# A change to a kernel

A Trainium2 kernel in Tile for eight cores. Each change is traced through the code before it is run; then its result is given, and at the end why.

## The inputs

From the reference program:

~~~python
kernel_name = 'mk_early_fusion_d1_tok_img512_r4_20bc75'
~~~

The reference program's inputs, by name, type and shape, before any split over the cores:

~~~text
x: bfloat16 [128, 3, 224, 224]
txt: bfloat16 [128, 77, 128]
L0_tok_W: bfloat16 [128, 2352]
L0_tok_b: bfloat16 [128]
L0_tok_class_token: bfloat16 [1, 128]
L0_tok_pos_embed: bfloat16 [65, 128]
L0_attn_Wq: bfloat16 [128, 128]
L0_attn_Wk: bfloat16 [128, 128]
L0_attn_Wv: bfloat16 [128, 128]
L0_attn_Wr: bfloat16 [128, 128]
L0_attn_alpha: bfloat16 [128]
L0_attn_beta: bfloat16 [128]
L0_ffn_Wq: bfloat16 [1024, 128]
L0_ffn_bq: bfloat16 [1024]
L0_ffn_keys: bfloat16 [8, 2, 128, 64]
L0_ffn_w_down_embed: bfloat16 [16384, 128]
L0_ffn_w_up_embed: bfloat16 [16384, 128]
~~~

## The kernel

This version passes the check below. Parts that the changes do not touch are left out, as marked.

~~~python
from contextlib import ExitStack
import concourse.bass as bass
import concourse.tile as tile
from concourse import mybir
from concourse.masks import make_identity
DT = mybir.dt
AL = mybir.AluOpType
AF = mybir.ActivationFunctionType
AX = mybir.AxisListType
F32, BF = DT.float32, DT.bfloat16
NIMG = 16
SEQ = 142
NTOK = NIMG * SEQ
NT = 18
HALF = 71
def input_shard_spec():
    ax = ("core_a", "core_b", "hbm")
    return {"x": (ax, None, None, None), "txt": (ax, None, None)}
GATHER = (0, 2, 4, 6, 9, 11, 13, 15)
def tile_cols(t):
    if t < 16:
        return 512 * (t // 4) + t % 4, 4
    return NTOK - 256 + (t - 16), 2
# ... lines 24 to 30 stand in the diff
    __slots__ = ("eng", "cost", "fn", "prio", "lat", "deps", "outs", "ndep", "ready", "end", "bufs", "seq")
# ... lines 32 to 42 stand in the diff
            for x in lst:
                buf, key = x if isinstance(x, tuple) else (x, None)
                for p, pk, pw in buf.hist:
                    if p is not o and (wr or pw) and (pk is None or key is None or pk == key):
                        o.deps.add(p)
# ... lines 48 to 70 stand in the diff
                for o in lst:
                    st = max(free[e], o.ready)
                    ok = True
                    for b in o.bufs:
                        if b.t is not None:
                            continue
                        s = slots.setdefault(b.tag, [])
                        if len(s) >= b.cap:
                            old = s[len(s) - b.cap]
                            if old.left:
                                ok = False
                                break
                            st = max(st, old.end + self.XLAT)
                    if not ok:
                        continue
                    k = (st, o.prio, o.seq)
                    if pick is None or k < pick[0]:
# ... lines 88 to 90 left out
            if best is None:
                for e, lst in cand.items():
                    print(e, [(o.prio, o.fn.__qualname__, [(b.tag, [x.left for x in slots.get(b.tag, [])[-b.cap:]]) for b in o.bufs if b.t is None]) for o in lst][:6])
            assert best is not None, "schedule is stuck"
            st, o = best[0][0], best[1]
            cand[o.eng].remove(o)
            for b in o.bufs:
                if b.t is None:
                    slots[b.tag].append(b)
                    b.t = b.make()
            free[o.eng] = st + o.cost
            busy[o.eng] += o.cost
            o.end = st + o.cost + o.lat
            for b in o.bufs:
                b.left -= 1
                b.end = max(b.end, o.end)
            o.fn()
            for p in o.outs:
                p.ndep -= 1
# ... lines 110 to 117 stand in the diff
    out = outs[0].ap()
    out_flat = out.rearrange("b n d -> (b n) d")
    wcat = nc.dram_tensor("wcat", [16384, 256], BF)
    es = ExitStack()
# ... lines 122 to 135 stand in the diff
    id32 = ct([128, 128], F32, "id32")
    V.tensor_copy(out=id32[:], in_=ident[:])
    onesm = ct([128, 128], F32, "onesm")
    V.memset(onesm[:], 1.0 / 128.0)
    epst = ct([128, 1], F32, "epst")
    V.memset(epst[:], 1e-5)
    h2 = ct([128, NIMG, SEQ], F32, "h2")
    tpi = ct([128, NTOK], BF, "tpi")
    tlo = ct([128, NTOK], BF, "tlo")
    tb = ct([128, NTOK], BF, "tb")
# ... lines 146 to 154 left out
    V.tensor_copy(out=iota128[:], in_=iou[:])
    iota16d = ct([128, 16, 2], U16, "iota16d")
    G.iota(iota16d[:], pattern=[[1, 16], [0, 2]], base=0, channel_multiplier=0)
    wq2 = ct([128, 2, 128], BF, "wq2")
    wqlo = ct([128, 128], BF, "wqlo")
    wkb = ct([128, 2, 128], F32, "wkb")
    wvT = ct([128, 128], F32, "wvT")
    wr = ct([128, 128], BF, "wr")
    wms = []
    for i in range(2):
# ... lines 165 to 173 stand in the diff
    nc.scalar.dma_start(out=W[:], in_=ins["L0_tok_W"][:, :])
    xv = ins["x"].ap().rearrange("b c (g r) w -> c g b r w", r=28)
    xts = []
    for c in range(3):
        xt = ld.tile([128, 28, 224], BF, name="xt", bufs=3)
        for g in range(8):
            nc.sync.dma_start(out=xt[g * 16:(g + 1) * 16], in_=xv[c, g])
        xts.append(xt)
    small = ld.tile([67, 128], BF, name="small")
    nc.scalar.dma_start(out=small[0:65], in_=ins["L0_tok_pos_embed"][:, :])
    nc.scalar.dma_start(out=small[65:66], in_=ins["L0_tok_class_token"][:, :])
    nc.scalar.dma_start(out=small[66:67], in_=ins["L0_tok_b"].ap().unsqueeze(0))
    tx = ld.tile([77, NIMG, 128], BF, name="tx")
    nc.scalar.dma_start(out=tx[:], in_=ins["txt"].ap().rearrange("b t d -> t b d"))
    wqa = ld.tile([128, 128], BF, name="wqa")
# ... lines 189 to 191 left out
    wva = ld.tile([128, 128], BF, name="wva")
    nc.scalar.dma_start(out=wva[:], in_=ins["L0_attn_Wv"][:, :])
    nc.scalar.dma_start(out=wr[:], in_=ins["L0_attn_Wr"][:, :])
    ab = ld.tile([128, 2, 128], BF, name="ab")
    nc.scalar.dma_start(out=ab[:, 0], in_=ins["L0_attn_alpha"].ap().unsqueeze(0).broadcast_to([128, 128]))
    nc.scalar.dma_start(out=ab[:, 1], in_=ins["L0_attn_beta"].ap().unsqueeze(0).broadcast_to([128, 128]))
    keys = ld.tile([128, 8, 2, 64], BF, name="keys")
    nc.scalar.dma_start(out=keys[:], in_=ins["L0_ffn_keys"].ap().rearrange("h c e f -> e h c f"))
    wqf = ld.tile([128, 8, 128], BF, name="wqf")
    nc.scalar.dma_start(out=wqf[:], in_=ins["L0_ffn_Wq"].ap().rearrange("(h q) d -> q h d", q=128))
    bq = ld.tile([128, 8], BF, name="bq")
    nc.scalar.dma_start(out=bq[:], in_=ins["L0_ffn_bq"].ap().rearrange("(h q) -> q h", q=128))
    nc.sync.dma_start(out=wcat[:, 0:128], in_=ins["L0_ffn_w_down_embed"][:, :])
    nc.sync.dma_start(out=wcat[:, 128:256], in_=ins["L0_ffn_w_up_embed"][:, :])
    WT = ld.tile([112, 21, 128], BF, name="WT")
    for k0 in range(0, 21, 8):
        n = min(8, 21 - k0)
        pt = bank_b()
# ... lines 210 to 252 stand in the diff
    V.tensor_copy(out=wq2[:, 0], in_=wqal[:])
    V.tensor_copy(out=wq2[:, 1], in_=wqa[:])
    V.tensor_tensor(out=wqlo[:], in0=wqal[:], in1=wq2[:, 0], op=AL.subtract)
    V.tensor_copy(out=wkb[:, 1], in_=wka[:])
    V.scalar_tensor_tensor(out=wkb[:, 0], in0=ab[:, 1], scalar=sc, in1=wka[:], op0=AL.mult, op1=AL.mult)
    keyT = ld.tile([128, 8, 128], F32, name="keyT")
    pt = bank_b()
    for h in range(8):
        P.transpose(pt[:, h], keys[:, h].rearrange("e c f -> e (c f)"), ident[:])
    S.activation(keyT[:], pt[:], AF.Copy)
    gsum = ld.tile([128, 8], F32, name="gsum")
    V.reduce_sum(out=gsum[:], in_=wqf[:], axis=AX.X)
    gq8 = ld.tile([128, 8], F32, name="gq8")
    V.tensor_tensor(out=gq8[:], in0=bq[:], in1=gsum[:], op=AL.subtract)
    V.tensor_scalar(out=gq8[:], in0=gq8[:], scalar1=1.0 / 128.0, scalar2=None, op0=AL.mult)
    wqe = ld.tile([128, 8, 128], F32, name="wqe")
    V.tensor_tensor(out=wqe[:], in0=wqf[:], in1=gq8[:].unsqueeze(2).broadcast_to([128, 8, 128]), op=AL.add)
    for h4 in range(2):
        for c in range(2):
            pm = bank_f()
            for k in range(4):
                P.matmul(pm[:, k * 128:(k + 1) * 128], wqe[c * 64:(c + 1) * 64, h4 * 4 + k], keyT[c * 64:(c + 1) * 64, h4 * 4 + k], start=True, stop=True)
            pmv = pm[:].rearrange("p (h e) -> p h e", h=4)
            hi = Mhi[:].rearrange("p (h c e) -> p h c e", h=8, c=2)[:, h4 * 4:h4 * 4 + 4, c]
# ... lines 277 to 420 stand in the diff
    sch = Sched()
    op = sch.op
    def buf(pool, shape, dt, name, cap):
        return Buf(lambda: pool.tile(shape, dt, name=name, tag=name, bufs=cap), name, cap)
    def bank(shape=(128, 512), dt=F32, name="R"):
# ... lines 426 to 436 stand in the diff
        bs = buf(ff, [128, 8, 8], F32, "bs", 1)
        pos = buf(ff, [128, 8, 8], U16, "pos", 2)
        for k in range(4):
            ps = bank()
            def scores(k=k, ps=ps):
                ks = slice(k * 512, (k + 1) * 512)
# ... lines 443 to 449 stand in the diff
                    v = ps[:, i * 128:(i + 1) * 128]
                    V.max(out=mv[:, h, c], in_=v)
                    V.max_index(out=mi[:, h, c], in_max=mv[:, h, c], in_values=v)
            op("V", 1.7, top8, r=[ps], w=[(mv, k), (mi, k)], prio=pr)
        mi2 = buf(ff, [128, 128, 2], BF, "mi2", 1)
        E = buf(ff, [128, 16, 8, 8], BF, "E", 1)
        th = buf(ff, [128, 8, 8], F32, "th", 1)
        d = buf(ff, [128, 8, 8], F32, "d", 1)
        sel = buf(ff, [128, 3, 8, 8], BF, "sel", 2)
        op("S", 0.4, lambda: S.activation(mi2[:], mi[:].rearrange("p h c k -> p (h c k)").unsqueeze(2).broadcast_to([128, 128, 2]), AF.Copy), r=[mi], w=[mi2], prio=pr)
        op("V", 0.6, lambda: V.tensor_tensor(out=sums[:], in0=mv[:, :, 0].unsqueeze(3).broadcast_to([128, 8, 8, 8]), in1=mv[:, :, 1].unsqueeze(2).broadcast_to([128, 8, 8, 8]), op=AL.add), r=[mv], w=[sums], prio=pr)
        def second():
            for h in range(8):
                sv = sums[:, h].rearrange("p a b -> p (a b)")
                V.max(out=bs[:, h], in_=sv)
# ... lines 465 to 471 stand in the diff
            V.tensor_scalar(out=r12[:, :, 1], in0=pos[:], scalar1=7, scalar2=None, op0=AL.bitwise_and)
            V.tensor_tensor(out=E[:], in0=r12[:].rearrange("p h c k -> p (h c) k").unsqueeze(2).broadcast_to([128, 16, 8, 8]), in1=rconst[:].unsqueeze(1).broadcast_to([128, 16, 8, 8]), op=AL.is_equal)
        op("V", 0.9, split, r=[pos], w=[r12, E], prio=pr)
        def decode():
            Ev = E[:].rearrange("p a r (x y) -> p (a r) x y", y=2)
            V.tensor_tensor(out=Ev, in0=Ev, in1=mi2[:].unsqueeze(2).broadcast_to([128, 128, 4, 2]), op=AL.mult)
            V.tensor_tensor(out=E[:, :, 0:4], in0=E[:, :, 0:4], in1=E[:, :, 4:8], op=AL.add)
            V.tensor_tensor(out=E[:, :, 0:2], in0=E[:, :, 0:2], in1=E[:, :, 2:4], op=AL.add)
            V.tensor_tensor(out=sel[:, 0:2].rearrange("p c h k -> p h c k"), in0=E[:, :, 0].rearrange("p (h c) k -> p h c k", c=2), in1=E[:, :, 1].rearrange("p (h c) k -> p h c k", c=2), op=AL.add)
        op("V", 1.5, decode, r=[mi2], w=[E, (sel, 0)], prio=pr)
        den = buf(ff, [128, 8, 8], F32, "den", 1)
# ... lines 483 to 494 stand in the diff
            for i in range(3):
                for j in (slice(0, 64), slice(64, 128)):
                    P.transpose(pt[j, i], sel[j, i].rearrange("p h k -> p (h k)"), ident[j, j])
        op("P", 0.25, turn, r=[sel], w=[pt, hold], prio=pr)
        return pt
    def gather_tile(n, t, pr, after):
        cols = tcols(t)
        wm = wmB[n % 2]
        T3 = buf(ff, [128, 3, 64], BF, "T3", 2)
        eidx = buf(ff, [128, 64], DT.uint32, "eidx", 2)
        pt = topk(t, pr - TG + 15, T3, after)
        op("V", 0.2, lambda: V.tensor_copy(out=T3[:], in_=pt[:]), r=[pt], w=[T3], prio=pr - TG + 15)
        op("V", 0.15, lambda: V.scalar_tensor_tensor(out=eidx[:], in0=T3[:, 0], scalar=128.0, in1=T3[:, 1], op0=AL.mult, op1=AL.add), r=[T3], w=[eidx], prio=pr - TG + 15)
        def spread():
            V.tensor_copy(out=wm[0:64, :, 0], in_=T3[0:64, 2])
            V.tensor_copy(out=wm[64:128, :, 1], in_=T3[64:128, 2])
        op("V", 0.25, spread, r=[T3], w=[wm], prio=pr)
        gx = Buf(lambda: pf.tile([128, 2, 128], F32, name="gx", tag="gx", bufs=1), "gx", 1)
        vals = buf(ff, [128, 64, 2], BF, "vals", 2)
        gl = buf(ff, [128, 64, 2], F32, "gl", 2)
        tbv = tb[:, cols].rearrange("p (j a) -> p a j", j=2)
        first = None
        for q in range(8):
            p1 = pr + q * TG / 8
            qs = slice(q * 8, (q + 1) * 8)
            Gs = []
            for k in range(8):
                Gt = buf(ff, [128, 256], BF, "Gt", 20)
                def fetch(Gt=Gt, p=q * 8 + k):
                    G.indirect_dma_start(out=Gt[:], out_offset=None, in_=wcat[:, :], in_offset=bass.IndirectOffsetOnAxis(ap=eidx[:, p:p + 1], axis=0))
                o = op("G", 0.96, fetch, r=[eidx], w=[Gt], prio=p1, lat=2.2)
                first = first or o
                Gs.append(Gt)
            gt = bank((128, 8, 128), BF)
            gT = buf(ff, [128, 8, 128], BF, "gT", 2)
            def flip(gt=gt, Gs=Gs):
                for k in range(8):
                    P.transpose(gt[:, k], Gs[k][:, 0:128], ident[:])
            op("P", 0.45, flip, r=Gs, w=[gt], prio=p1)
            op("S", 0.92, lambda gt=gt, gT=gT: S.activation(gT[:], gt[:], AF.Copy), r=[gt], w=[gT], prio=p1)
            def down(q=q, gT=gT):
                xp = gx[:, 0].rearrange("p (a j) -> p a j", j=2)
                for k in range(8):
# ... lines 538 to 545 stand in the diff
                    p = q * 8 + k
                    P.matmul(ov_[:, p], Gs[k][:, 128:256], vals[:, p], start=True, stop=True)
            op("P", 0.3, up, r=[(vals, q)] + Gs, w=[(gx, 8 + q)], prio=p1)
        fT = buf(ff, [128, 128], BF, "fT", 2)
        p1 = pr + TG
        op("V", 0.2, lambda: V.tensor_tensor(out=fT[:], in0=gx[:, 1], in1=h2f[:, cols], op=AL.add), r=[gx], w=[fT], prio=p1)
        pt2 = bank((128, 128), BF)
        op("P", 0.06, lambda: P.transpose(pt2[:], fT[:], ident[:]), r=[fT], w=[pt2], prio=p1)
        op("V", 0.15, lambda: V.tensor_copy(out=fin[:, t], in_=pt2[:]), r=[pt2], w=[(finB, t)], prio=p1)
        return first
    def dense_tile(t, pr, after):
        cols = tcols(t)
        pq = pr - 25
        T3 = buf(fd, [128, 3, 64, 2], BF, "T3d", 2)
        i1u = buf(fd, [128, 3, 64, 2], U16, "i1u", 2)
        pt = topk(t, pq, T3, after)
# ... lines 562 to 571 left out
        for q in range(4):
            g = buf(fd, [128, 32, 128], BF, "Gc", 6)
            for b in range(8):
# ... lines 575 to 578 left out
                p1 = pr + (q * 8 + b) * 0.4
# ... lines 580 to 584 left out
        for c in range(4):
# ... lines 586 to 588 left out
            op("V", 0.33, lambda H=H, c=c: V.tensor_tensor(out=H[:], in0=iota16d[:].unsqueeze(1).broadcast_to([128, 16, 16, 2]), in1=i1u[:, 1, c * 16:(c + 1) * 16].unsqueeze(2).broadcast_to([128, 16, 16, 2]), op=AL.is_equal), r=[i1u], w=[H], prio=p0)
            for u in range(2):
                o0 = c * 16 + u * 8
                A = buf(fd, [128, 8, 128], BF, "A1h", 2)
                B = buf(fd, [128, 8, 128], BF, "B1h", 2)
                op("V", 0.6, lambda A=A, H=H, u=u, o0=o0: V.tensor_tensor(out=A[:].rearrange("p t (a x y) -> p t a x y", a=16, y=2), in0=H[:, u * 8:u * 8 + 8].unsqueeze(3).broadcast_to([128, 8, 16, 4, 2]), in1=L[:, o0:o0 + 8].unsqueeze(2).broadcast_to([128, 8, 16, 4, 2]), op=AL.mult), r=[H, L], w=[A], prio=p0 + u * 2)
                op("V", 0.6, lambda B=B, o0=o0: V.tensor_tensor(out=B[:].rearrange("p t (x y) -> p t x y", y=2), in0=iota128[:].rearrange("p (x y) -> p x y", y=2).unsqueeze(1).broadcast_to([128, 8, 64, 2]), in1=T3[:, 1, o0:o0 + 8].unsqueeze(2).broadcast_to([128, 8, 64, 2]), op=AL.is_equal), r=[T3], w=[B], prio=p0 + u * 2)
                for v in range(2):
                    for j in range(2):
# ... lines 598 to 602 left out
                        p1 = p0 + u * 2 + v
# ... lines 604 to 606 left out
            for q in range(4):
                def mul(q=q, c=c, psb=psb):
                    gv = Gc[q][:].rearrange("p i (j a) -> p i j a", j=2)[:, :, :, c * 16:(c + 1) * 16]
                    V.tensor_tensor(out=gv, in0=gv, in1=psb[:, q * 32:(q + 1) * 32], op=AL.mult)
                op("V", 0.6, mul, r=[psb], w=[Gc[q]], prio=p0 + 5)
        ac = Buf(lambda: pf.tile([128, 128], F32, name="ac", tag="ac", bufs=1), "ac", 1)
        p1 = pr + 35
        for q in range(4):
            for b in range(4):
                def upp(q=q, b=b):
                    if q == 0 and b == 0:
                        P.matmul(ac[:], h2f[:, cols], id32[:], start=True, stop=False)
                    for i in range(b * 8, b * 8 + 8):
                        P.matmul(ac[:], Gc[q][:, i], wup[:, q * 32 + i], start=False, stop=(q == 3 and i == 31))
                op("P", 0.45, upp, r=[Gc[q]], w=[ac], prio=p1)
        op("S", 0.2, lambda: S.activation(fin[:, t], ac[:], AF.Copy), r=[ac], w=[(finB, t)], prio=p1)
# ... lines 623 to 634 stand in the diff
    with tc.collective(replica_groups=[list(range(8))], shared_outs=[every[:, :, :]], sems=1) as cc:
        (recv,) = cc.sems
        inc = cc.remote_dma_broadcast_einops(every[:, :, :], fin[:].rearrange("p t d -> p (t d)"), remote_sem=recv, repeat="R p f -> S p R f")
        cc.wait_inc(recv, 16, acquire=[every[:, :, :]])
    ov = out_flat.rearrange("(r n) d -> r n d", r=8)
    for g in range(5):
        if g < 4:
# ... lines 642 to 647 left out
    es.close()
~~~

## The check

Each version is built for the chip and then run in the instruction-level simulator with its race detector on. The run must end, and the outputs must be finite and agree with the reference within bounds. A version can fail by a data race, a semaphore race, a deadlock, NaN or inf, wrong values, a read of memory that it has not written, or a refusal by the build. The simulator fills memory that was never written with NaN and refuses most reads of bytes that still belong to an earlier tile. Tile gives a tile its slot at its first write; tiles of one tag take their slots in the order in which the code first writes them, while other ready work may be reordered; a deadlock over slots is found when the kernel is built.

## Change 1, to the kernel above

~~~diff
--- before.py
+++ after.py
@@ -24,7 +24,7 @@
 class Buf:
     def __init__(self, make=None, tag=None, cap=None, tile=None):
         self.make, self.tag, self.cap, self.t = make, tag, cap, tile
-        self.hist, self.users, self.left, self.end = [], 0, 0, 0.0
+        self.hist, self.left, self.end = [], 0, 0.0
     def __getitem__(self, key):
         return self.t[key]
 class Op:
@@ -32,11 +32,14 @@
 class Sched:
     XLAT = 0.2
     def __init__(self):
-        self.ops = []
+        self.todo = self.nops = 0
+        self.ops, self.slots, self.cand, self.free, self.busy, self.span = [], {}, {}, {}, {}, 0.0
     def op(self, eng, cost, fn, r=(), w=(), prio=0.0, lat=0.0, after=()):
         o = Op()
         o.eng, o.cost, o.fn, o.prio, o.lat = eng, cost, fn, prio, lat
-        o.deps, o.outs, o.bufs, o.seq = set(), [], [], len(self.ops)
+        o.deps, o.outs, o.bufs, o.end = set(), [], [], None
+        self.nops += 1
+        o.seq = self.nops
         for a in after:
             o.deps.add(a)
         for lst, wr in ((r, False), (w, True)):
@@ -48,23 +51,27 @@
                 buf.hist.append((o, key, wr))
                 if buf not in o.bufs:
                     o.bufs.append(buf)
-                    buf.users += 1
         self.ops.append(o)
         return o
-    def run(self):
-        slots, cand, free = {}, {}, {}
-        for o in self.ops:
-            o.ndep, o.ready = len(o.deps), 0.0
-            for p in o.deps:
+    def run(self, until=None):
+        slots, cand, free, busy = self.slots, self.cand, self.free, self.busy
+        new, self.ops = self.ops, []
+        for o in new:
+            live = [p for p in o.deps if p.end is None]
+            o.ndep = len(live)
+            o.ready = max([p.end + (self.XLAT if p.eng != o.eng else 0.0) for p in o.deps if p.end is not None], default=0.0)
+            for p in live:
                 p.outs.append(o)
             for b in o.bufs:
-                b.left = b.users
+                b.left += 1
             free.setdefault(o.eng, 0.0)
+            busy.setdefault(o.eng, 0.0)
             cand.setdefault(o.eng, [])
-            if not o.deps:
+            if not live:
                 cand[o.eng].append(o)
-        todo, busy = len(self.ops), dict.fromkeys(free, 0.0)
-        while todo:
+        self.todo += len(new)
+        until = set(until) if until is not None else None
+        while self.todo and (until is None or until):
             best = None
             for e, lst in cand.items():
                 pick = None
@@ -110,8 +117,10 @@
                 p.ready = max(p.ready, o.end + (self.XLAT if p.eng != o.eng else 0.0))
                 if not p.ndep:
                     cand[p.eng].append(p)
-            todo -= 1
-        self.busy, self.span = busy, max(o.end for o in self.ops)
+            self.todo -= 1
+            self.span = max(self.span, o.end)
+            if until is not None:
+                until.discard(o)
 def kernel(tc, ins, outs):
     nc = tc.nc
     V, S, G, P = nc.vector, nc.scalar, nc.gpsimd, nc.tensor
@@ -122,14 +131,13 @@
     cst = es.enter_context(tc.sbuf_pool(name="cst", bufs=1))
     ff = es.enter_context(tc.sbuf_pool(name="ff", bufs=2))
     pf = es.enter_context(tc.psum_pool(name="pf", bufs=1))
-    pa_cm = tc.psum_pool(name="pa", bufs=1)
-    pa = pa_cm.__enter__()
+    pd = es.enter_context(tc.psum_pool(name="pd", bufs=1))
     def ct(shape, dt, name):
         return cst.tile(shape, dt, name=name)
     def bank_f(name="A"):
-        return pa.tile([128, 512], F32, name=name, tag="A", bufs=6)
+        return pd.tile([128, 512], F32, name=name, tag="R", bufs=6)
     def bank_b(name="Ab"):
-        return pa.tile([128, 8, 128], BF, name=name, tag="A", bufs=6)
+        return pd.tile([128, 8, 128], BF, name=name, tag="R", bufs=6)
     S.preload_act_table_set("natural_log_exp_and_others")
     ident = ct([128, 128], BF, "ident")
     make_identity(nc, ident[:])
@@ -165,9 +173,6 @@
         wm = ff.tile([128, 64, 2], BF, name=f"wm{i}", bufs=1)
         V.memset(wm[:], 0.0)
         wms.append(wm)
-    hh_cm = tc.sbuf_pool(name="hh", bufs=1)
-    hh = hh_cm.__enter__()
-    h0 = hh.tile([128, NIMG, SEQ], F32, name="h0")
     ld_cm = tc.sbuf_pool(name="ld", bufs=1)
     ld = ld_cm.__enter__()
     W = ld.tile([128, 2352], BF, name="W")
@@ -210,43 +215,6 @@
         for k in range(n):
             P.transpose(pt[:112, k], W[:, (k0 + k) * 112:(k0 + k + 1) * 112], ident[:])
         V.tensor_copy(out=WT[:, k0:k0 + n], in_=pt[:112, :n])
-    acc = [pf.tile([128, 512], F32, name="acc0", tag="gx"), pf.tile([128, 512], F32, name="acc1", tag="ac")]
-    for k in range(21):
-        c, q = k // 7, k % 7
-        if q == 0:
-            xg = ld.tile([128, 8, 784], BF, name="xg", bufs=2)
-            V.tensor_copy(out=xg[:].rearrange("p g (r w) -> p g r w", w=28), in_=xts[c][:].rearrange("p r (g w) -> p g r w", w=28))
-        pt = bank_b()
-        for gx in range(8):
-            P.transpose(pt[:112, gx], xg[:, gx, q * 112:(q + 1) * 112], ident[:])
-        XT = ld.tile([112, 8, 128], BF, name="XT", bufs=3)
-        if k % 2:
-            S.activation(XT[:], pt[:112], AF.Copy)
-        else:
-            V.tensor_copy(out=XT[:], in_=pt[:112])
-        for i in range(2):
-            P.matmul(acc[i][:], WT[:, k], XT[:, i * 4:(i + 1) * 4], start=(k == 0), stop=(k == 20))
-    pt = bank_b()
-    P.transpose(pt[:, 0, :67], small[:], ident[:67, :67])
-    P.transpose(pt[:, 1], wva[:], ident[:])
-    smT = ld.tile([128, 67], F32, name="smT")
-    V.tensor_copy(out=smT[:], in_=pt[:, 0, :67])
-    V.tensor_copy(out=wvT[:], in_=pt[:, 1])
-    cls = ld.tile([128, 1], F32, name="cls")
-    V.tensor_tensor(out=cls[:], in0=smT[:, 65:66], in1=smT[:, 0:1], op=AL.mult)
-    V.tensor_copy(out=h0[:, :, 0], in_=cls[:].broadcast_to([128, NIMG]))
-    for i0 in range(0, NIMG, 8):
-        pt = bank_b()
-        for i in range(8):
-            P.transpose(pt[:, i, :77], tx[:, i0 + i], ident[:77, :77])
-        S.activation(h0[:, i0:i0 + 8, 65:142], pt[:, :, :77], AF.Copy)
-    for gx in range(8):
-        V.scalar_tensor_tensor(
-            out=h0[:, :, 1 + gx:65:8].rearrange("p b g -> p g b"),
-            in0=acc[gx // 4][:, (gx % 4) * 128:(gx % 4 + 1) * 128].rearrange("p (g b) -> p g b", b=16),
-            scalar=smT[:, 66:67],
-            in1=smT[:, 1 + gx:65:8].unsqueeze(2).broadcast_to([128, 8, 16]),
-            op0=AL.add, op1=AL.mult)
     sc = 128.0 ** -0.5
     wqal = ld.tile([128, 128], F32, name="wqal")
     V.scalar_tensor_tensor(out=wqal[:], in0=ab[:, 0], scalar=sc, in1=wqa[:], op0=AL.mult, op1=AL.mult)
@@ -277,144 +245,50 @@
             lo = Mlo[:].rearrange("p (h c e) -> p h c e", h=8, c=2)[:, h4 * 4:h4 * 4 + 4, c]
             S.activation(hi, pmv, AF.Copy)
             V.tensor_tensor(out=lo, in0=pmv, in1=hi, op=AL.subtract)
+    acc = [pf.tile([128, 512], F32, name="acc0", tag="gx"), pf.tile([128, 512], F32, name="acc1", tag="ac")]
+    for k in range(21):
+        c, q = k // 7, k % 7
+        if q == 0:
+            xg = ld.tile([128, 8, 784], BF, name="xg", bufs=2)
+            V.tensor_copy(out=xg[:].rearrange("p g (r w) -> p g r w", w=28), in_=xts[c][:].rearrange("p r (g w) -> p g r w", w=28))
+        pt = bank_b()
+        for gx in range(8):
+            P.transpose(pt[:112, gx], xg[:, gx, q * 112:(q + 1) * 112], ident[:])
+        XT = ld.tile([112, 8, 128], BF, name="XT", bufs=3)
+        if k % 2:
+            S.activation(XT[:], pt[:112], AF.Copy)
+        else:
+            V.tensor_copy(out=XT[:], in_=pt[:112])
+        for i in range(2):
+            P.matmul(acc[i][:], WT[:, k], XT[:, i * 4:(i + 1) * 4], start=(k == 0), stop=(k == 20))
+    pt = bank_b()
+    P.transpose(pt[:, 0, :67], small[:], ident[:67, :67])
+    P.transpose(pt[:, 1], wva[:], ident[:])
+    smT = ld.tile([128, 67], F32, name="smT")
+    V.tensor_copy(out=smT[:], in_=pt[:, 0, :67])
+    V.tensor_copy(out=wvT[:], in_=pt[:, 1])
+    cls = ld.tile([128, 1], F32, name="cls")
+    V.tensor_tensor(out=cls[:], in0=smT[:, 65:66], in1=smT[:, 0:1], op=AL.mult)
+    V.tensor_copy(out=h2[:, :, 0], in_=cls[:].broadcast_to([128, NIMG]))
+    for i0 in range(0, NIMG, 8):
+        pt = bank_b()
+        for i in range(8):
+            P.transpose(pt[:, i, :77], tx[:, i0 + i], ident[:77, :77])
+        S.activation(h2[:, i0:i0 + 8, 65:142], pt[:, :, :77], AF.Copy)
+    for gx in range(8):
+        V.scalar_tensor_tensor(
+            out=h2[:, :, 1 + gx:65:8].rearrange("p b g -> p g b"),
+            in0=acc[gx // 4][:, (gx % 4) * 128:(gx % 4 + 1) * 128].rearrange("p (g b) -> p g b", b=16),
+            scalar=smT[:, 66:67],
+            in1=smT[:, 1 + gx:65:8].unsqueeze(2).broadcast_to([128, 8, 16]),
+            op0=AL.add, op1=AL.mult)
     ld_cm.__exit__(None, None, None)
-    fr_cm = tc.sbuf_pool(name="fr", bufs=2, reuse_waits="tile")
+    fr_cm = tc.sbuf_pool(name="fr", bufs=1, reuse_waits="tile")
+    wp = es.enter_context(tc.sbuf_pool(name="wp", bufs=1))
     fr = fr_cm.__enter__()
-    NP = 4
-    def layer_norm(srcs):
-        cs, ves, ys = [], [], []
-        for src in srcs:
-            pm = bank_f()
-            P.matmul(pm[:, :284], onesm[:], src, start=True, stop=True)
-            c = fr.tile([128, 284], F32, name="lnc", bufs=NP)
-            V.tensor_tensor(out=c[:], in0=src, in1=pm[:, :284], op=AL.subtract)
-            sq = fr.tile([128, 284], F32, name="lnsq")
-            S.activation(sq[:], c[:], AF.Square)
-            pv = bank_f()
-            P.matmul(pv[:, :284], onesm[:], sq[:], start=True, stop=True)
-            ve = fr.tile([128, 284], F32, name="lnve")
-            S.activation(ve[:], pv[:, :284], AF.Ln, bias=epst[:])
-            rs = fr.tile([128, 284], F32, name="lnrs")
-            S.activation(rs[:], ve[:], AF.Exp, scale=-0.5)
-            V.tensor_tensor(out=c[:], in0=c[:], in1=rs[:], op=AL.mult)
-            ys.append(c)
-        return ys
-    def softmax_prod(bank):
-        e = fr.tile([HALF, 2, 128], F32, name="sme", bufs=3)
-        m = fr.tile([HALF, 2], F32, name="smm", bufs=3)
-        s = fr.tile([HALF, 2], F32, name="sms", bufs=3)
-        qe = fr.tile([HALF, 2, 128], F32, name="smq", bufs=4)
-        bv = bank[:].rearrange("p (a t d) -> p a t d", a=2, t=2)
-        V.tensor_reduce(out=m[:], in_=bv[:HALF, :, 0], axis=AX.X, op=AL.max, negate=True)
-        for a in range(2):
-            S.activation(e[:, a], bv[:HALF, a, 0], AF.Exp, bias=m[:, a:a + 1], accum_out=s[:, a:a + 1])
-        V.tensor_tensor(out=qe[:], in0=bv[:HALF, :, 1], in1=e[:], op=AL.mult)
-        r = fr.tile([HALF, 2], F32, name="smr", bufs=4)
-        V.reciprocal(out=r[:], in_=s[:])
-        return qe, r
-    for sg in range(NIMG // 2 // NP):
-        prs = [sg * NP + i for i in range(NP)]
-        h0v = [h0[:, pr * 2:pr * 2 + 2].rearrange("p b n -> p (b n)") for pr in prs]
-        h2v = [h2[:, pr * 2:pr * 2 + 2].rearrange("p b n -> p (b n)") for pr in prs]
-        ys = layer_norm(h0v)
-        xhs, xls = [], []
-        for y in ys:
-            xh = fr.tile([128, 284], BF, name="xh", bufs=NP)
-            S.activation(xh[:], y[:], AF.Copy)
-            xl = fr.tile([128, 284], BF, name="xl", bufs=NP)
-            V.tensor_tensor(out=xl[:], in0=y[:], in1=xh[:], op=AL.subtract)
-            xhs.append(xh)
-            xls.append(xl)
-        wkhs, wkls = [], []
-        for i in range(NP):
-            xh, xl = xhs[i], xls[i]
-            sp = []
-            for b in range(2):
-                pb = bank_f()
-                for a in range(2):
-                    cs = slice(b * SEQ + a * HALF, b * SEQ + (a + 1) * HALF)
-                    o = pb[:HALF, a * 256:(a + 1) * 256]
-                    w2 = wq2[:].rearrange("p a d -> p (a d)")
-                    P.matmul(o, xh[:, cs], w2, start=True, stop=False)
-                    P.matmul(o[:, 0:128], xh[:, cs], wqlo[:], start=False, stop=False)
-                    P.matmul(o, xl[:, cs], w2, start=False, stop=True)
-                sp.append(softmax_prod(pb))
-            pg = bank_f()
-            for b in range(2):
-                qe, r = sp[b]
-                for a in range(2):
-                    P.matmul(pg[:, b * 128:(b + 1) * 128], r[:, a:a + 1].broadcast_to([HALF, 128]), qe[:, a], start=(a == 0), stop=(a == 1))
-            wk2 = fr.tile([128, 2, 2, 128], F32, name="wk2")
-            for b in range(2):
-                V.tensor_tensor(out=wk2[:, b], in0=wkb[:], in1=pg[:, b * 128:(b + 1) * 128].unsqueeze(1).broadcast_to([128, 2, 128]), op=AL.mult)
-            wkh = fr.tile([128, 2, 2, 128], BF, name="wkh", bufs=NP)
-            S.activation(wkh[:], wk2[:], AF.Copy)
-            wkl = fr.tile([128, 2, 2, 128], BF, name="wkl", bufs=NP)
-            V.tensor_tensor(out=wkl[:], in0=wk2[:], in1=wkh[:], op=AL.subtract)
-            wkhs.append(wkh)
-            wkls.append(wkl)
-        mhs, mls = [], []
-        for i in range(NP):
-            xh, xl, wkh, wkl = xhs[i], xls[i], wkhs[i], wkls[i]
-            sp = []
-            for b in range(2):
-                pb = bank_f()
-                for a in range(2):
-                    cs = slice(b * SEQ + a * HALF, b * SEQ + (a + 1) * HALF)
-                    o = pb[:HALF, a * 256:(a + 1) * 256]
-                    for n, (lx, wx) in enumerate(((xh, wkh), (xl, wkh), (xh, wkl))):
-                        P.matmul(o, lx[:, cs], wx[:, b].rearrange("p a d -> p (a d)"), start=(n == 0), stop=(n == 2))
-                sp.append(softmax_prod(pb))
-            pk = bank_f()
-            for b in range(2):
-                pe, r = sp[b]
-                for a in range(2):
-                    P.matmul(pk[:, b:b + 1], pe[:, a], r[:, a:a + 1], start=(a == 0), stop=(a == 1))
-            gk = fr.tile([128, 2], F32, name="gk")
-            V.tensor_copy(out=gk[:], in_=pk[:, :2])
-            wvs = fr.tile([128, 2, 128], F32, name="wvs")
-            V.tensor_tensor(out=wvs[:], in0=wvT[:].unsqueeze(1).broadcast_to([128, 2, 128]), in1=gk[:].unsqueeze(2).broadcast_to([128, 2, 128]), op=AL.mult)
-            wvh = fr.tile([128, 2, 128], BF, name="wvh")
-            S.activation(wvh[:], wvs[:], AF.Copy)
-            wvl = fr.tile([128, 2, 128], BF, name="wvl")
-            V.tensor_tensor(out=wvl[:], in0=wvs[:], in1=wvh[:], op=AL.subtract)
-            pM = bank_f()
-            for b in range(2):
-                o = pM[:, b * 128:(b + 1) * 128]
-                P.matmul(o, wvh[:, b], wr[:], start=True, stop=False)
-                P.matmul(o, wvl[:, b], wr[:], start=False, stop=False)
-                P.matmul(o, ident[:], wq2[:, 1], start=False, stop=True)
-            pMv = pM[:, :256].rearrange("p (b d) -> p b d", b=2)
-            mh = fr.tile([128, 2, 128], BF, name="mh", bufs=NP)
-            S.activation(mh[:], pMv, AF.Copy)
-            ml = fr.tile([128, 2, 128], BF, name="ml", bufs=NP)
-            V.tensor_tensor(out=ml[:], in0=pMv, in1=mh[:], op=AL.subtract)
-            mhs.append(mh)
-            mls.append(ml)
-        for i in range(NP):
-            xh, xl, mh, ml = xhs[i], xls[i], mhs[i], mls[i]
-            po = bank_f()
-            for b in range(2):
-                o = po[:, b * SEQ:(b + 1) * SEQ]
-                cs = slice(b * SEQ, (b + 1) * SEQ)
-                P.matmul(o, mh[:, b], xh[:, cs], start=True, stop=False)
-                P.matmul(o, mh[:, b], xl[:, cs], start=False, stop=False)
-                P.matmul(o, ml[:, b], xh[:, cs], start=False, stop=True)
-            V.tensor_tensor(out=h2v[i], in0=po[:, :284], in1=h0v[i], op=AL.add)
-        ys = layer_norm(h2v)
-        for i, y in enumerate(ys):
-            cs = slice(prs[i] * 284, (prs[i] + 1) * 284)
-            S.activation(tpi[:, cs], y[:], AF.Identity, bias=1.0)
-            V.scalar_tensor_tensor(out=tlo[:, cs], in0=y[:], scalar=1.0, in1=tpi[:, cs], op0=AL.add, op1=AL.subtract)
-            S.activation(tb[:, cs], y[:], AF.Copy)
-    fr_cm.__exit__(None, None, None)
-    hh_cm.__exit__(None, None, None)
-    pa_cm.__exit__(None, None, None)
     h2f = h2[:].rearrange("p b n -> p (b n)")
-    fd = es.enter_context(tc.sbuf_pool(name="fd", bufs=2, reuse_waits="tile"))
-    pd = es.enter_context(tc.psum_pool(name="pd", bufs=1, reuse_waits="tile"))
-    wdT = fd.tile([128, 16384], BF, name="wdT", bufs=1)
-    wup = fd.tile([128, 128, 128], BF, name="wup", bufs=1)
+    wdT = wp.tile([128, 16384], BF, name="wdT")
+    wup = wp.tile([128, 128, 128], BF, name="wup")
     nc.sync.dma_start_transpose(out=wdT[:], in_=ins["L0_ffn_w_down_embed"][:, :])
     nc.sync.dma_start(out=wup[:], in_=ins["L0_ffn_w_up_embed"].ap().rearrange("(p a) d -> p a d", a=128))
     wdv = wdT[:].rearrange("d (p a) -> d a p", a=128)
@@ -426,11 +300,137 @@
         return Buf(lambda: pd.tile(list(shape), dt, name=name, tag="R", bufs=6), "R", 6)
     finB = Buf(tile=fin)
     wmB = [Buf(tile=w) for w in wms]
+    h2B, tokB = Buf(tile=h2), Buf(tile=tpi)
+    early = [True]
+    def layer_norm(src, key, pr):
+        pm, pv = bank(), bank()
+        c = buf(fr, [128, 284], F32, "lnc", 5)
+        sq = buf(fr, [128, 284], F32, "lnsq", 2)
+        ve = buf(fr, [128, 284], F32, "lnve", 2)
+        rs = buf(fr, [128, 284], F32, "lnrs", 2)
+        op("P", 0.5, lambda: P.matmul(pm[:, :284], onesm[:], src, start=True, stop=True), r=[(h2B, key)], w=[pm], prio=pr)
+        op("V", 0.37, lambda: V.tensor_tensor(out=c[:], in0=src, in1=pm[:, :284], op=AL.subtract), r=[(h2B, key), pm], w=[c], prio=pr)
+        op("S", 0.3, lambda: S.activation(sq[:], c[:], AF.Square), r=[c], w=[sq], prio=pr + 1)
+        op("P", 0.5, lambda: P.matmul(pv[:, :284], onesm[:], sq[:], start=True, stop=True), r=[sq], w=[pv], prio=pr + 1)
+        op("S", 0.3, lambda: S.activation(ve[:], pv[:, :284], AF.Ln, bias=epst[:]), r=[pv], w=[ve], prio=pr + 1)
+        op("S", 0.3, lambda: S.activation(rs[:], ve[:], AF.Exp, scale=-0.5), r=[ve], w=[rs], prio=pr + 1)
+        op("V", 0.37, lambda: V.tensor_tensor(out=c[:], in0=c[:], in1=rs[:], op=AL.mult), r=[rs], w=[c], prio=pr + 1)
+        return c
+    def softmax_prod(pb, pr):
+        e = buf(fr, [HALF, 2, 128], F32, "sme", 4)
+        m = buf(fr, [HALF, 2], F32, "smm", 4)
+        s = buf(fr, [HALF, 2], F32, "sms", 4)
+        qe = buf(fr, [HALF, 2, 128], F32, "smq", 6)
+        rc = buf(fr, [HALF, 2], F32, "smr", 6)
+        def view():
+            return pb[:].rearrange("p (a t d) -> p a t d", a=2, t=2)
+        op("V", 0.34, lambda: V.tensor_reduce(out=m[:], in_=view()[:HALF, :, 0], axis=AX.X, op=AL.max, negate=True), r=[pb], w=[m], prio=pr)
+        def ex():
+            for a in range(2):
+                S.activation(e[:, a], view()[:HALF, a, 0], AF.Exp, bias=m[:, a:a + 1], accum_out=s[:, a:a + 1])
+        op("S", 0.5, ex, r=[pb, m], w=[e, s], prio=pr)
+        def fin_():
+            V.tensor_tensor(out=qe[:], in0=view()[:HALF, :, 1], in1=e[:], op=AL.mult)
+            V.reciprocal(out=rc[:], in_=s[:])
+        op("V", 0.45, fin_, r=[pb, e, s], w=[qe, rc], prio=pr)
+        return qe, rc
+    def attention(i, pr):
+        hv = h2[:, i * 2:i * 2 + 2].rearrange("p b n -> p (b n)")
+        y = layer_norm(hv, i, pr)
+        xh = buf(fr, [128, 284], BF, "xh", 6)
+        xl = buf(fr, [128, 284], BF, "xl", 6)
+        op("S", 0.3, lambda: S.activation(xh[:], y[:], AF.Copy), r=[y], w=[xh], prio=pr + 2)
+        op("V", 0.37, lambda: V.tensor_tensor(out=xl[:], in0=y[:], in1=xh[:], op=AL.subtract), r=[y, xh], w=[xl], prio=pr + 2)
+        sp = []
+        for b in range(2):
+            pb = bank()
+            def qmm(b=b, pb=pb):
+                w2 = wq2[:].rearrange("p a d -> p (a d)")
+                for a in range(2):
+                    cs = slice(b * SEQ + a * HALF, b * SEQ + (a + 1) * HALF)
+                    o = pb[:HALF, a * 256:(a + 1) * 256]
+                    P.matmul(o, xh[:, cs], w2, start=True, stop=False)
+                    P.matmul(o[:, 0:128], xh[:, cs], wqlo[:], start=False, stop=False)
+                    P.matmul(o, xl[:, cs], w2, start=False, stop=True)
+            op("P", 0.6, qmm, r=[xh, xl], w=[pb], prio=pr + 2)
+            sp.append(softmax_prod(pb, pr + 3))
+        pg = bank()
+        def gmm():
+            for b in range(2):
+                qe, rc = sp[b]
+                for a in range(2):
+                    P.matmul(pg[:, b * 128:(b + 1) * 128], rc[:, a:a + 1].broadcast_to([HALF, 128]), qe[:, a], start=(a == 0), stop=(a == 1))
+        op("P", 0.9, gmm, r=[x for z in sp for x in z], w=[pg], prio=pr + 4)
+        wk2 = buf(fr, [128, 2, 2, 128], F32, "wk2", 2)
+        wkh = buf(fr, [128, 2, 2, 128], BF, "wkh", 4)
+        wkl = buf(fr, [128, 2, 2, 128], BF, "wkl", 4)
+        def scale_k():
+            for b in range(2):
+                V.tensor_tensor(out=wk2[:, b], in0=wkb[:], in1=pg[:, b * 128:(b + 1) * 128].unsqueeze(1).broadcast_to([128, 2, 128]), op=AL.mult)
+        op("V", 0.68, scale_k, r=[pg], w=[wk2], prio=pr + 4)
+        op("S", 0.48, lambda: S.activation(wkh[:], wk2[:], AF.Copy), r=[wk2], w=[wkh], prio=pr + 4)
+        op("V", 0.6, lambda: V.tensor_tensor(out=wkl[:], in0=wk2[:], in1=wkh[:], op=AL.subtract), r=[wk2, wkh], w=[wkl], prio=pr + 4)
+        sp2 = []
+        for b in range(2):
+            pb = bank()
+            def kmm(b=b, pb=pb):
+                for a in range(2):
+                    cs = slice(b * SEQ + a * HALF, b * SEQ + (a + 1) * HALF)
+                    o = pb[:HALF, a * 256:(a + 1) * 256]
+                    for n, (lx, wx) in enumerate(((xh, wkh), (xl, wkh), (xh, wkl))):
+                        P.matmul(o, lx[:, cs], wx[:, b].rearrange("p a d -> p (a d)"), start=(n == 0), stop=(n == 2))
+            op("P", 0.68, kmm, r=[xh, xl, wkh, wkl], w=[pb], prio=pr + 5)
+            sp2.append(softmax_prod(pb, pr + 6))
+        pk = bank()
+        def gkmm():
+            for b in range(2):
+                pe, rc = sp2[b]
+                for a in range(2):
+                    P.matmul(pk[:, b:b + 1], pe[:, a], rc[:, a:a + 1], start=(a == 0), stop=(a == 1))
+        op("P", 0.5, gkmm, r=[x for z in sp2 for x in z], w=[pk], prio=pr + 7)
+        gk = buf(fr, [128, 2], F32, "gk", 2)
+        wvs = buf(fr, [128, 2, 128], F32, "wvs", 2)
+        wvh = buf(fr, [128, 2, 128], BF, "wvh", 2)
+        wvl = buf(fr, [128, 2, 128], BF, "wvl", 2)
+        def scale_v():
+            V.tensor_copy(out=gk[:], in_=pk[:, :2])
+            V.tensor_tensor(out=wvs[:], in0=wvT[:].unsqueeze(1).broadcast_to([128, 2, 128]), in1=gk[:].unsqueeze(2).broadcast_to([128, 2, 128]), op=AL.mult)
+        op("V", 0.45, scale_v, r=[pk], w=[gk, wvs], prio=pr + 7)
+        op("S", 0.27, lambda: S.activation(wvh[:], wvs[:], AF.Copy), r=[wvs], w=[wvh], prio=pr + 7)
+        op("V", 0.34, lambda: V.tensor_tensor(out=wvl[:], in0=wvs[:], in1=wvh[:], op=AL.subtract), r=[wvs, wvh], w=[wvl], prio=pr + 7)
+        pM = bank()
+        def mmm():
+            for b in range(2):
+                o = pM[:, b * 128:(b + 1) * 128]
+                P.matmul(o, wvh[:, b], wr[:], start=True, stop=False)
+                P.matmul(o, wvl[:, b], wr[:], start=False, stop=False)
+                P.matmul(o, ident[:], wq2[:, 1], start=False, stop=True)
+        op("P", 0.36, mmm, r=[wvh, wvl], w=[pM], prio=pr + 8)
+        mh = buf(fr, [128, 2, 128], BF, "mh", 4)
+        ml = buf(fr, [128, 2, 128], BF, "ml", 4)
+        op("S", 0.27, lambda: S.activation(mh[:], pM[:, :256].rearrange("p (b d) -> p b d", b=2), AF.Copy), r=[pM], w=[mh], prio=pr + 8)
+        op("V", 0.34, lambda: V.tensor_tensor(out=ml[:], in0=pM[:, :256].rearrange("p (b d) -> p b d", b=2), in1=mh[:], op=AL.subtract), r=[pM, mh], w=[ml], prio=pr + 8)
+        po = bank()
+        def omm():
+            for b in range(2):
+                cs = slice(b * SEQ, (b + 1) * SEQ)
+                o = po[:, cs]
+                P.matmul(o, mh[:, b], xh[:, cs], start=True, stop=False)
+                P.matmul(o, mh[:, b], xl[:, cs], start=False, stop=False)
+                P.matmul(o, ml[:, b], xh[:, cs], start=False, stop=True)
+        op("P", 0.4, omm, r=[xh, xl, mh, ml], w=[po], prio=pr + 9)
+        op("V", 0.37, lambda: V.tensor_tensor(out=hv, in0=po[:, :284], in1=hv, op=AL.add), r=[po], w=[(h2B, i)], prio=pr + 9)
+        y2 = layer_norm(hv, i, pr + 10)
+        cs = slice(i * 284, (i + 1) * 284)
+        op("S", 0.3, lambda: S.activation(tpi[:, cs], y2[:], AF.Identity, bias=1.0), r=[y2], w=[(tokB, i)], prio=pr + 12)
+        op("V", 0.37, lambda: V.scalar_tensor_tensor(out=tlo[:, cs], in0=y2[:], scalar=1.0, in1=tpi[:, cs], op0=AL.add, op1=AL.subtract), r=[y2], w=[(tokB, i)], prio=pr + 12)
+        op("S", 0.3, lambda: S.activation(tb[:, cs], y2[:], AF.Copy), r=[y2], w=[(tokB, i)], prio=pr + 12)
     def tcols(t):
         base, st = tile_cols(t)
         return slice(base, base + 127 * st + 1, st)
     def topk(t, pr, hold, after=()):
         cols = tcols(t)
+        toks = [(tokB, i) for i in range(cols.start // 284, (cols.stop - 1) // 284 + 1)]
         mv = buf(ff, [128, 8, 2, 8], F32, "mv", 2)
         mi = buf(ff, [128, 8, 2, 8], U16, "mi", 2)
         sums = buf(ff, [128, 8, 8, 8], F32, "sums", 1)
@@ -443,7 +443,7 @@
                 P.matmul(ps[:], tpi[:, cols], Mhi[:, ks], start=True, stop=False)
                 P.matmul(ps[:], tpi[:, cols], Mlo[:, ks], start=False, stop=False)
                 P.matmul(ps[:], tlo[:, cols], Mhi[:, ks], start=False, stop=True)
-            op("P", 0.65, scores, w=[ps], prio=pr, after=after)
+            op("P", 0.65, scores, r=toks, w=[ps], prio=pr, after=after)
             def top8(k=k, ps=ps):
                 for i in range(4):
                     h, c = k * 2 + i // 2, i % 2
@@ -465,7 +465,14 @@
                 V.max_index(out=pos[:, h], in_max=bs[:, h], in_values=sv)
             V.tensor_tensor(out=d[:], in0=bs[:], in1=bs[:, :, 0:1].broadcast_to([128, 8, 8]), op=AL.subtract)
         op("V", 2.3, second, r=[sums], w=[bs, pos, d], prio=pr)
-        op("S", 0.12, lambda: S.activation(th[:], d[:], AF.Tanh, scale=0.5), r=[d], w=[th], prio=pr)
+        kind = []
+        def expo():
+            kind.append(early[0])
+            if early[0]:
+                S.activation(th[:], d[:], AF.Exp)
+            else:
+                S.activation(th[:], d[:], AF.Tanh, scale=0.5)
+        op("S", 0.12, expo, r=[d], w=[th], prio=pr)
         r12 = buf(ff, [128, 8, 2, 8], U16, "r12", 2)
         def split():
             V.tensor_scalar(out=r12[:, :, 0], in0=pos[:], scalar1=3, scalar2=None, op0=AL.logical_shift_right)
@@ -483,12 +490,15 @@
         ex = buf(ff, [128, 8, 8], F32, "ex", 1)
         sm = buf(ff, [128, 8], F32, "sm", 2)
         def weights():
-            V.tensor_scalar(out=den[:], in0=th[:], scalar1=-1.0, scalar2=1.0, op0=AL.mult, op1=AL.add)
-            V.reciprocal(out=den[:], in_=den[:])
-            V.scalar_tensor_tensor(out=ex[:], in0=th[:], scalar=1.0, in1=den[:], op0=AL.add, op1=AL.mult)
-            V.reduce_sum(out=sm[:], in_=ex[:], axis=AX.X)
+            e = th
+            if not kind[0]:
+                e = ex
+                V.tensor_scalar(out=den[:], in0=th[:], scalar1=-1.0, scalar2=1.0, op0=AL.mult, op1=AL.add)
+                V.reciprocal(out=den[:], in_=den[:])
+                V.scalar_tensor_tensor(out=ex[:], in0=th[:], scalar=1.0, in1=den[:], op0=AL.add, op1=AL.mult)
+            V.reduce_sum(out=sm[:], in_=e[:], axis=AX.X)
             V.reciprocal(out=sm[:], in_=sm[:])
-            V.tensor_tensor(out=sel[:, 2], in0=ex[:], in1=sm[:].unsqueeze(2).broadcast_to([128, 8, 8]), op=AL.mult)
+            V.tensor_tensor(out=sel[:, 2], in0=e[:], in1=sm[:].unsqueeze(2).broadcast_to([128, 8, 8]), op=AL.mult)
         op("V", 0.8, weights, r=[th], w=[den, ex, sm, (sel, 1)], prio=pr)
         pt = bank((128, 3, 64), BF)
         def turn():
@@ -538,8 +548,31 @@
                     p = q * 8 + k
                     P.matmul(xp[:, p], gT[:, k], tbv[:, p], start=True, stop=True)
             op("P", 0.3, down, r=[gT], w=[(gx, q)], prio=p1)
-            op("S", 0.12, lambda qs=qs: S.activation(gl[:, qs], gx[:, 0].rearrange("p (a j) -> p a j", j=2)[:, qs], AF.Gelu_apprx_tanh), r=[(gx, q)], w=[(gl, q)], prio=p1)
-            op("V", 0.1, lambda qs=qs: V.tensor_tensor(out=vals[:, qs], in0=gl[:, qs], in1=wm[:, qs], op=AL.mult), r=[(gl, q), wm], w=[(vals, q)], prio=p1)
+            kind = []
+            gs = buf(ff, [128, 8, 2], F32, "gs", 2)
+            def arg(qs=qs, kind=kind, gs=gs):
+                kind.append(early[0])
+                if early[0]:
+                    x = gx[:, 0].rearrange("p (a j) -> p a j", j=2)[:, qs]
+                    V.tensor_copy(out=gs[:], in_=x)
+                    V.tensor_tensor(out=gl[:, qs], in0=gs[:], in1=gs[:], op=AL.mult)
+                    V.tensor_scalar(out=gl[:, qs], in0=gl[:, qs], scalar1=0.044715, scalar2=1.0, op0=AL.mult, op1=AL.add)
+                    V.tensor_tensor(out=gl[:, qs], in0=gl[:, qs], in1=gs[:], op=AL.mult)
+            def act(qs=qs, kind=kind):
+                if kind and kind[0]:
+                    S.activation(gl[:, qs], gl[:, qs], AF.Exp, scale=-2.0 * (2.0 / 3.141592653589793) ** 0.5)
+                else:
+                    S.activation(gl[:, qs], gx[:, 0].rearrange("p (a j) -> p a j", j=2)[:, qs], AF.Gelu_apprx_tanh)
+            def weigh(qs=qs, kind=kind, gs=gs):
+                if kind and kind[0]:
+                    V.tensor_scalar(out=gl[:, qs], in0=gl[:, qs], scalar1=1.0, scalar2=None, op0=AL.add)
+                    V.reciprocal(out=gl[:, qs], in_=gl[:, qs])
+                    V.tensor_tensor(out=gl[:, qs], in0=gl[:, qs], in1=gs[:], op=AL.mult)
+                V.tensor_tensor(out=vals[:, qs], in0=gl[:, qs], in1=wm[:, qs], op=AL.mult)
+            if n == 0:
+                op("V", 0.3, arg, r=[(gx, q)], w=[gs, (gl, q)], prio=p1)
+            op("S", 0.12, act, r=[(gx, q)], w=[(gl, q)], prio=p1)
+            op("V", 0.3 if n == 0 else 0.1, weigh, r=[wm] + ([gs] if n == 0 else []), w=[(gl, q), (vals, q)], prio=p1)
             def up(q=q, Gs=Gs):
                 ov_ = gx[:, 1].rearrange("p (j a) -> p a j", j=2)
                 for k in range(8):
@@ -623,12 +656,20 @@
         return first
     last_dn = []
     TG, dense = 62.0, [t for t in range(NT) if t not in GATHER]
-    TD = len(GATHER) * TG / len(dense)
+    TD = (len(GATHER) * TG - 50) / len(dense)
     fg, fdn = [None, None], [None, None]
+    for i in range(NIMG // 2):
+        attention(i, i * 8.0)
+    front = list(sch.ops)
     for n, t in enumerate(GATHER):
-        fg.append(gather_tile(n, t, n * TG - 20, [x for x in fg[-1:] if x]))
+        fg.append(gather_tile(n, t, 20 + n * TG, [x for x in fg[-1:] if x]))
+    sch.run(until=front)
+    early[0] = False
+    fr_cm.__exit__(None, None, None)
+    fd = es.enter_context(tc.sbuf_pool(name="fd", bufs=1, reuse_waits="tile"))
+    print('SCHED', sch.span, sch.busy)
     for i, t in enumerate(dense):
-        fdn.append(dense_tile(t, 10 + i * TD, [x for x in fdn[-1:] if x]))
+        fdn.append(dense_tile(t, 70 + i * TD, [x for x in fdn[-1:] if x]))
     sch.run()
     print('SCHED', sch.span, sch.busy)
     every = nc.dram_tensor("every", [128, 8, NT * 128], BF)
~~~

### Trace

1. Hunks in order.
 - `Buf`/`Op`/`Sched`: `users` is dropped, `left` counts up inside `run`, and `run(until=...)` becomes resumable with `slots`, `cand`, `free` and `busy` kept on the object.
 - PSUM: pool `pa` is replaced by `pd` (tag "R", 6 banks), opened at the start.
 - `hh`/`h0` are removed; the embedding block moves later and writes `h2`.
 - `fr` is reopened beside a new pool `wp` (`wdT`, `wup`).
 - The attention code becomes scheduler ops; `h2B` and `tokB` are added.
 - `topk`: `r=toks`, and Exp or Tanh chosen by `early[0]`.
 - `gather_tile`: a Gelu from Exp for `n == 0`, new buffer `gs`.
 - Tail: `front`, `run(until=front)`, `fr` exit, `fd` entry, dense tiles, `run()`.

2. Scheduler resumption. Can a second-run op wait on an op already issued? `live = [p for p in o.deps if p.end is None]` counts only unissued ones, and `o.end` starts as None in `op`. Old unissued ops receive the new op through `p.outs.append(o)`, and the common code decrements `ndep`. `self.todo` carries over: the first run adds attention and gather ops, and the second adds dense ops. `until` is a private set, emptied by `until.discard(o)`. No dependency is lost.

3. Could a slot be handed over too early because `left` is filled only in `run`? All attention and gather ops are registered before the first run, so each of their Bufs has its full count. Dense Bufs are new in the second run. `old.left` must be zero before a new tile of the tag is made, so the emitted order itself is a valid serial order: every use of the evicted tile is written earlier in the code. Slot order in Tile then follows an order free of cycles.

4. PSUM count. `pd` holds 6 banks under "R"; `pf` holds "gx" and "ac", one each: 8 of 8. `bank_f` is 512×4 = 2048 B and `bank_b` is 8×128×2 = 2048 B, one bank each. `acc0`/`acc1` take "gx"/"ac" and are last read by the eight `scalar_tensor_tensor` calls; later `gx` and `ac` tiles follow by tag order. It fits.

5. SBUF. `ld` now coexists with no `hh`, so that phase shrinks by 16×142×4 = 9088 B. In the final phase `wdT` and `wup` (32768 B each) move from `fd` to `wp`, and the growth is `gs`, 2×64 B. In between, `fr` sits where `fd` will. `fr`: lnc 5680, sq/ve/rs 6816, sme 4096, smq 6144, xh/xl 6816, wk2 4096, wkh/wkl 8192, wvs 2048, wvh/wvl 2048, mh/ml 4096, plus small ones: about 50 KB. `fd` holds Gc alone at 6×8192 = 49152 B, plus A1h/B1h 8192 B and T3d/i1u 3072 B, so `fr` is the smaller of the two. No new peak of consequence.

6. Pool stack. `wp` is entered, then `fr`; `fr` exits, then `fd` enters. Does an unissued op still use `fr`? Every `buf(fr, ...)` op comes from `attention`, and `front = list(sch.ops)` is taken directly after the eight calls, so `until` empties only when all are issued. The gather ops still pending use `ff`, `pf` and `pd`.

7. Moved embedding block. `xts`, `WT`, `small`, `tx`, `wva` are `ld` tiles written above; the block still precedes `ld_cm.__exit__`. `h2` gets column 0 (cls), 1..64 (eight strided writes) and 65..141 (text): all 142. The query and key block moved ahead of it reads, of the loaded tiles, only `wqa`, `wka`, `ab`, `keys`, `wqf`, `bq`. `wvT` is written before attention.

8. In-place residual. `V.tensor_tensor(out=hv, in0=po[:, :284], in1=hv, op=AL.add)` overwrites the LN input. The earlier readers are the first LN's matmul and subtract, both `r=[(h2B, key)]`; the add is `w=[(h2B, i)]` and depends on them. The second LN reads under the same key after it. Only one PSUM operand, which the Trainium skill permits on VectorE.

9. LN and softmax ops. `c` is written, squared on ScalarE, then rescaled with `w=[c]`, so the write waits for the Square. `fin_` reads `pb`, `e`, `s`. `gmm` reads both pairs. Matmul flags: in `gmm`, b=0 stops before b=1 starts; in `qmm` each 256-column half finishes before the other's start; `omm` and `mmm` likewise. A start clears bits of the bank but not data, as the Trainium skill's PSUM page states, so a finished half survives.

10. Early top-k. Tile 0: columns 0..508, step 4, `stop` 509, keys 0 and 508//284 = 1. Tile 9: base 1025, last 1533, keys 3..5. Tile 16: base 2016, last 2270, keys 7..7. `tpi`, `tlo`, `tb` are all written under `(tokB, i)`, so scores wait for all three. `tb` and `h2f` are read later in the gather without listing, but only downstream of the same scores.

11. Exp/Tanh choice. `kind.append(early[0])` happens in `expo`; `weights` has `r=[th]` and follows it. With Exp, `e = th` holds exp(d), d ≤ 0; with Tanh, (1+t)/(1−t) = exp(d). Both give the same softmax. In the early case `den` and `ex` are made but not written; nothing reads them, and a tile gets its slot only at a first write, so no slot is consumed.

12. Gelu. `gl` = (0.044715x²+1)x, then exp(−2√(2/π)·gl), +1, reciprocal, times `gs` = x: x·sigmoid(2√(2/π)(x+0.044715x³)), which is the tanh Gelu. `gs` is written by `arg` and read by `weigh` (`r` includes `gs`); `arg`, `act`, `weigh` all write `(gl, q)`, so they stay in order. `kind` is bound per q through defaults. For n ≠ 0 `kind` stays empty and the Gelu table is used, correct even if issued early. If `arg` ran early and `act` late, `kind[0]` still selects Exp.

13. Could the Exp overflow? For x near −10.2, the argument is about 1.596×57.6 ≈ 92, above 88.7, giving inf; then 1/inf = 0 and the product is zero. The output stays finite; an intermediate inf needs |x| above 10, and the input scale is not printed. This stays a small open risk.

14. Can the greedy scheduler get stuck, tripping `assert best is not None`? One shape would be six "R" banks all `pb` whose `fin_` wait for "smq", with six "smq" held by pairs waiting for a `pg` bank. A bank freed by the second `fin_` of a pair becomes usable at `old.end + XLAT`, the same time its `gmm` is ready, and the tie goes to lower priority number, which is `gmm` of the earlier block (8i+4 against 8i'+2). For "xh" (cap 6) and "lnc" (cap 5): at most blocks 6 and 7 can hold "lnc" while lacking "xh", leaving three for second LNs. The stall looks avoided, but is not excluded by count alone.

15. `wp` overlays `ld`; Tile orders the `wdT`/`wup` DMAs after the `ld` tiles' releases. `dense_tile` reads `wup` and `wdv` from the new tiles, and `fd` is bound before the first `dense_tile` call.

16. Weighing. No race, stale read or wrong formula was found. The riskiest access is the in-place `hv` write, closed by `w=[(h2B, i)]` against the LN readers. The remaining risks are a scheduler stall over "R"/"smq" and an intermediate inf. The forecast is a pass.

Verdict before the run: it passes the check (chance of passing: 75 in 100).

### Result

The version produced NaN or inf.

~~~text
concourse.bass_interp.WorkerFailure: Worker process crashed during simulation: 1 (exit code 1), 2 (exit code 1), 3 (exit code 1), 4 (exit code 1), 5 (exit code 1), 6 (exit code 1), 7 (exit code 1), 8 (exit code 1)
Worker 1 raised bass_rust.NonfiniteError: dt.float32@gl_1671_set:[[128, 128], [1, 16]]_acted has 811 nonfinite elements, 39.599609375%
(The other workers' errors are in this exception's `raised`, and on stderr.)
~~~

## Trying a fix

Step 13 found it. The message's [128, 16] `gl` is one `qs` of `act`: 811 of 2048 elements are not finite, 39.6 percent, as wide negative `x` would give through Exp. The argument needs a bound below, set in `arg` before Exp.

~~~diff
--- before.py
+++ after.py
@@ -559,4 +559,5 @@
                     V.tensor_scalar(out=gl[:, qs], in0=gl[:, qs], scalar1=0.044715, scalar2=1.0, op0=AL.mult, op1=AL.add)
                     V.tensor_tensor(out=gl[:, qs], in0=gl[:, qs], in1=gs[:], op=AL.mult)
+                    V.tensor_scalar(out=gl[:, qs], in0=gl[:, qs], scalar1=-50.0, scalar2=None, op0=AL.max)
             def act(qs=qs, kind=kind):
                 if kind and kind[0]:
~~~

With the bound at -50, Exp sees at most about 79.8 and gives about 5e34, finite in fp32. Its reciprocal is about 2e-35, so the product with `x` is negligible, as Gelu is there. The other early Exp takes `d` of at most 0. No buffer or dependency is added. What remains is a later fault that this early stop hid, such as one over the reused pools; a pass is likely. Chance of passing: 86 in 100.

The patched version passed the check.

The run bears out the bound at -50: the finiteness check no longer stops at `gl`, and no second fault appeared. It was not run on a chip. The patch cures the overflow itself and adds no ordering between engines. It adds one VectorE instruction for each `q` of the tile with `n == 0` when `arg` takes its Exp path.

## Why change 1 failed

Float32 exp overflows above about 88.7, and the check fails a version on inf even where later arithmetic absorbs it; both rules come from float32 and the check. Before the change `gather_tile` used `AF.Gelu_apprx_tanh` for all its tiles, which writes no such exponential to `gl`; the dense tiles' lines are left out. On a chip an infinite `gl` and the bounded value should both lead `weigh` to a negligible product (not run).

The trace in hindsight. Step 13 found the place and the arithmetic, then misjudged it. It wrote "1/inf = 0 and the product is zero. The output stays finite", testing only the output, although the check lists NaN or inf as a failure without limiting it to outputs.

It left the case as "a small open risk" because the input scale is not printed. The code shows `down` multiplying a gathered row by `tb`, a layer-normalised token over 128 features, with no `128.0 ** -0.5` factor such as attention has. With weights of order one, sums of spread near 11 would follow, which already pass -10 often (about 18 % of a centred normal). The reported share points to a larger spread still; the exact scale remains unprinted.

Step 12 checked the identity only as algebra, not as float32. Step 16 kept the intermediate inf as a remaining risk, named the in-place `hv` write the riskiest access, and forecast a pass.

Step 14's possible scheduler stall was not met: the patched version was built and ran to the end.

To carry over. When a fused Gelu is rewritten with Exp, bound the exponent over the input's range before that instruction: an inf that a later reciprocal would absorb still fails a check that inspects intermediate results.
